# Whole ViT block in raw Bass: patch embedding, grouped-query attention and a top-2 mixture of experts, with hand-written semaphores and engine loops

A Trainium2 kernel in raw Bass, reviewed for correctness before it was run.

## The reference

~~~python
import numpy as np
import jax
import jax.numpy as jnp
def _softmax(x, axis=-1):
    return jax.nn.softmax(x, axis=axis)
def _gelu(x):
    return jax.nn.gelu(x, approximate=True)
def _silu(x):
    return jax.nn.silu(x)
def _sigmoid(x):
    return jax.nn.sigmoid(x)
def _layernorm(x, axis=-1, eps=1e-05):
    m = jnp.mean(x, axis=axis, keepdims=True)
    v = jnp.var(x, axis=axis, keepdims=True)
    return (x - m) / jnp.sqrt(v + eps)
def _scatter_add(tgt, idx, src, axis=0):
    return tgt.at[idx].add(src)
def _segment_sum(src, seg, n):
    return jax.ops.segment_sum(src, seg, n)
kernel_name = 'mk_vit_tower_d1_tok_img1024_r4_2e0b2f'
def setup_inputs(seed: int=0):
    np.random.seed(seed)
    _w = jnp.asarray
    def _rec_inputs():
        import jax
        import jax.numpy as jnp
        _rk = jax.random.key(seed)
        x = -0.00016672 + 0.999947 * jax.random.normal(jax.random.fold_in(_rk, 1), (16, 3, 96, 96), jnp.float32)
        return x
    x = _rec_inputs()
    def _L0_tok_setup():
        import jax, jax.numpy as jnp
        import numpy as np
        B, C, H, Wd = (64, 3, 96, 96)
        PH, PW, D = (16, 16, 256)
        PATCH_DIM = C * PH * PW
        N_TOK = H // PH * (Wd // PW)
        key = jax.random.key(seed)
        k1, k2, k3, k4, k5 = jax.random.split(key, 5)
        x = jax.random.normal(k1, (B, C, H, Wd), dtype=jnp.float32)
        W = jax.random.normal(k2, (D, PATCH_DIM), dtype=jnp.float32) * PATCH_DIM ** (-0.5)
        b = jax.random.normal(k3, (D,), dtype=jnp.float32) * 0.02
        cls_token = jax.random.normal(k4, (1, 1, D), dtype=jnp.float32)
        pos_embedding = jax.random.normal(k5, (1, N_TOK + 1, D), dtype=jnp.float32) * 0.02
        return {'x': x, 'W': W, 'b': b, 'cls_token': cls_token, 'pos_embedding': pos_embedding}
    _L0_tok_all = _L0_tok_setup()
    _L0_tok_in = {k: v for k, v in _L0_tok_all.items() if k in ('W', 'b', 'cls_token', 'pos_embedding')}
    del _L0_tok_all
    def _L0_attn_setup():
        import jax, jax.numpy as jnp
        import numpy as np
        B, S, DIN, DIM = (1, 1024, 256, 256)
        NH, NKV = (16, 4)
        HD = DIM // NH
        GS = NH // NKV
        key = jax.random.key(seed)
        ks = jax.random.split(key, 5)
        def w(k, shape, fan_in):
            return jax.random.normal(k, shape, jnp.float32) * fan_in ** (-0.5)
        return {'x': jax.random.normal(ks[0], (B, S, DIN), jnp.float32), 'wq': w(ks[1], (DIM, DIN), DIN), 'wk': w(ks[2], (NKV * HD, DIN), DIN), 'wv': w(ks[3], (NKV * HD, DIN), DIN), 'wo': w(ks[4], (DIM, DIM), DIM)}
    _L0_attn_all = _L0_attn_setup()
    _L0_attn_in = {k: v for k, v in _L0_attn_all.items() if k in ('wq', 'wk', 'wv', 'wo')}
    del _L0_attn_all
    def _L0_ffn_setup():
        import jax, jax.numpy as jnp
        import numpy as np
        NUM_EXPERTS = 8
        NUM_SELECTED = 2
        EXPERT_CAPACITY = 128
        NUM_GROUPS = 8
        def _routing(xg, w_router):
            G, T, H = xg.shape
            logits = jnp.einsum('gth,he->gte', xg, w_router)
            probs = jax.nn.softmax(logits, axis=-1)
            _gate, idx = jax.lax.top_k(probs, NUM_SELECTED)
            idx_kt = jnp.swapaxes(idx, 1, 2).reshape(G, -1)
            expert_mask = jax.nn.one_hot(idx_kt, NUM_EXPERTS, dtype=jnp.int32)
            priority = jnp.cumsum(expert_mask, axis=1) * expert_mask - 1
            priority = priority.reshape(G, NUM_SELECTED, T, NUM_EXPERTS)
            priority = jnp.swapaxes(priority, 1, 2).max(axis=2)
            dispatch = jax.nn.one_hot(priority, EXPERT_CAPACITY, dtype=xg.dtype)
            combine = probs[..., None] * dispatch
            return (dispatch, combine)
        key = jax.random.key(seed)
        k1, k2, k3, k4 = jax.random.split(key, 4)
        B, S, H, F = (8, 512, 256, 1024)
        return {'x': jax.random.normal(k1, (B, S, H), jnp.float32), 'w_router': jax.random.normal(k2, (H, NUM_EXPERTS), jnp.float32) * 0.02, 'wi': jax.random.normal(k3, (NUM_EXPERTS, H, F), jnp.float32) * 0.02, 'wo': jax.random.normal(k4, (NUM_EXPERTS, F, H), jnp.float32) * 0.02}
    _L0_ffn_all = _L0_ffn_setup()
    _L0_ffn_in = {k: v for k, v in _L0_ffn_all.items() if k in ('w_router', 'wi', 'wo')}
    del _L0_ffn_all
    return {'x': x, 'L0_tok_W': _L0_tok_in['W'], 'L0_tok_b': _L0_tok_in['b'], 'L0_tok_cls_token': _L0_tok_in['cls_token'], 'L0_tok_pos_embedding': _L0_tok_in['pos_embedding'], 'L0_attn_wq': _L0_attn_in['wq'], 'L0_attn_wk': _L0_attn_in['wk'], 'L0_attn_wv': _L0_attn_in['wv'], 'L0_attn_wo': _L0_attn_in['wo'], 'L0_ffn_w_router': _L0_ffn_in['w_router'], 'L0_ffn_wi': _L0_ffn_in['wi'], 'L0_ffn_wo': _L0_ffn_in['wo']}
def reference(x, L0_tok_W, L0_tok_b, L0_tok_cls_token, L0_tok_pos_embedding, L0_attn_wq, L0_attn_wk, L0_attn_wv, L0_attn_wo, L0_ffn_w_router, L0_ffn_wi, L0_ffn_wo):
    import jax
    import jax.numpy as jnp
    def _L0_tok_ref(x, W, b, cls_token, pos_embedding):
        import jax, jax.numpy as jnp
        import numpy as np
        B, C, H, Wd = (64, 3, 96, 96)
        PH, PW, D = (16, 16, 256)
        PATCH_DIM = C * PH * PW
        N_TOK = H // PH * (Wd // PW)
        Bc = x.shape[0]
        nh, nw = (H // PH, Wd // PW)
        patches = x.reshape(Bc, C, nh, PH, nw, PW)
        patches = patches.transpose(0, 2, 4, 1, 3, 5).reshape(Bc, nh * nw, PATCH_DIM)
        tokens = jnp.einsum('bnp,dp->bnd', patches, W) + b
        cls = jnp.broadcast_to(cls_token, (Bc, 1, D))
        tokens = jnp.concatenate([cls, tokens], axis=1)
        return tokens + pos_embedding
    def _L0_attn_ref(x, wq, wk, wv, wo):
        import jax, jax.numpy as jnp
        import numpy as np
        B, S, DIN, DIM = (1, 1024, 256, 256)
        NH, NKV = (16, 4)
        HD = DIM // NH
        GS = NH // NKV
        b, s, _ = x.shape
        q = (x @ wq.T).reshape(b, s, NKV, GS, HD)
        k = (x @ wk.T).reshape(b, s, NKV, HD)
        v = (x @ wv.T).reshape(b, s, NKV, HD)
        scale = jnp.asarray(HD ** 0.5, x.dtype)
        att = jnp.einsum('bsgmd,btgd->bgmst', q, k) / scale
        causal = jnp.triu(jnp.ones((s, s), bool), 1)
        att = jnp.where(causal, -jnp.inf, att)
        att = jax.nn.softmax(att, axis=-1)
        ctx = jnp.einsum('bgmst,btgd->bsgmd', att, v).reshape(b, s, DIM)
        return ctx @ wo.T
    def _L0_ffn_ref(x, w_router, wi, wo):
        import jax, jax.numpy as jnp
        import numpy as np
        NUM_EXPERTS = 8
        NUM_SELECTED = 2
        EXPERT_CAPACITY = 128
        NUM_GROUPS = 8
        def _routing(xg, w_router):
            G, T, H = xg.shape
            logits = jnp.einsum('gth,he->gte', xg, w_router)
            probs = jax.nn.softmax(logits, axis=-1)
            _gate, idx = jax.lax.top_k(probs, NUM_SELECTED)
            idx_kt = jnp.swapaxes(idx, 1, 2).reshape(G, -1)
            expert_mask = jax.nn.one_hot(idx_kt, NUM_EXPERTS, dtype=jnp.int32)
            priority = jnp.cumsum(expert_mask, axis=1) * expert_mask - 1
            priority = priority.reshape(G, NUM_SELECTED, T, NUM_EXPERTS)
            priority = jnp.swapaxes(priority, 1, 2).max(axis=2)
            dispatch = jax.nn.one_hot(priority, EXPERT_CAPACITY, dtype=xg.dtype)
            combine = probs[..., None] * dispatch
            return (dispatch, combine)
        B, S, H = x.shape
        T = B * S // NUM_GROUPS
        xg = x.reshape(NUM_GROUPS, T, H)
        dispatch, combine = _routing(xg, w_router)
        expert_in = jnp.einsum('gth,gtec->gech', xg, dispatch)
        h = jax.nn.gelu(jnp.einsum('gech,ehf->gecf', expert_in, wi))
        expert_out = jnp.einsum('gecf,efh->gech', h, wo)
        out = jnp.einsum('gech,gtec->gth', expert_out, combine)
        return out.reshape(B, S, H)
    h = _L0_tok_ref(x, L0_tok_W, L0_tok_b, L0_tok_cls_token, L0_tok_pos_embedding)
    h = h + _L0_attn_ref(_layernorm(h, axis=-1), L0_attn_wq, L0_attn_wk, L0_attn_wv, L0_attn_wo)
    h = h + _L0_ffn_ref(_layernorm(h, axis=-1), L0_ffn_w_router, L0_ffn_wi, L0_ffn_wo)
    return h
_drawn_inputs = setup_inputs
def setup_inputs(seed=0):
    import zlib
    import numpy as np
    out = dict(_drawn_inputs(seed))
    spreads = {}
    factors = {'L0_tok_pos_embedding': 2.708, 'L0_ffn_w_router': 2.749}
    for name, (base, spread) in spreads.items():
        noise = np.random.default_rng([zlib.crc32(name.encode()), seed]).standard_normal(out[name].shape)
        drawn = base * np.exp(spread * noise) if base else spread * noise
        out[name] = jnp.asarray(drawn.astype(out[name].dtype))
    for name, factor in factors.items():
        out[name] = (out[name] * factor).astype(out[name].dtype)
    return out
~~~

## The kernel

A first version; none has passed the check yet.

The kernel runs the full block in fp32 on one core: patch tokens with position rows, layer norm, causal attention over 16 images of 37 tokens, then an eight-expert top-2 feed-forward. Attention handles two images per step, with block-diagonal K and V so that heads of different groups share one matmul. Tokens are ranked per expert on chip, scattered into 128-row expert tiles in DRAM, run through 17 tiles whose expert index is loaded into a register, and gathered back with their gates. Every ordering between engines is an explicit semaphore, and large SBUF regions are reused between phases so that all expert weights stay resident.

~~~python
from contextlib import ExitStack
import numpy as np
import concourse.bass as bass
from concourse import mybir
F32 = mybir.dt.float32
BF16 = mybir.dt.bfloat16
I32 = mybir.dt.int32
ALU = mybir.AluOpType
ACT = mybir.ActivationFunctionType
AX = mybir.AxisListType
P = 128
B, C, IMG, PATCH, D = 16, 3, 96, 16, 256
GRID = IMG // PATCH
S = GRID * GRID + 1
N = B * S
NC = -(-N // P)
NP = NC * P
LAST = N - (NC - 1) * P
KP = C * PATCH * PATCH // P
KD = D // P
NKV, GS, HD = 4, 4, 16
GT = NKV * S
MS = 2 * S
G2 = 2 * (HD + 1)
IG = 2
NG = B // IG
HALF = N // 2
E, F, TOPK = 8, 1024, 2
FC = F // P
TILES = (N * TOPK + E * (P - 1)) // P
EPS = 1e-5
NEWTON = 4
NEG = -1e30
C_IDENT = 0
C_AMASK = C_IDENT + P
C_GMASK = C_AMASK + GT
C_VMASK = C_GMASK + NKV
C_UPPER = C_VMASK + 2
C_VALID = C_UPPER + P
C_REVERSED = C_VALID + NC
C_TILE = C_REVERSED + E
C_END = C_TILE + TILES
def constants():
    c = np.zeros((P, C_END), np.float32)
    p = np.arange(P)
    c[:, C_IDENT:C_IDENT + P] = np.eye(P)
    c[:, C_AMASK:C_AMASK + GT] = np.where(np.arange(GT)[None] % S > p[:, None] % S, NEG, 0.0)
    c[:, C_GMASK:C_GMASK + NKV] = (p[:, None] % (NKV * HD)) // HD == np.arange(NKV)[None]
    c[:, C_VMASK:C_VMASK + 2] = p[:, None] // S == np.arange(2)[None]
    c[:, C_UPPER:C_UPPER + P] = p[:, None] < p[None]
    c[:, C_VALID:C_VALID + NC] = np.arange(NC)[None] * P + p[:, None] < N
    c[:, C_REVERSED:C_REVERSED + E] = E - np.arange(E)[None]
    c[:, C_TILE:C_TILE + TILES] = np.arange(TILES)[None]
    return c
def position_rows():
    n = np.arange(NP)
    rows = np.zeros((S + 2, NP), np.float32)
    for s in range(S):
        rows[s] = (n % S == s) & (n < N)
    rows[S] = (n % S != 0) & (n < N)
    rows[S + 1] = (n % S == 0) & (n < N)
    return rows
def vit_block(nc, patches, w_tok, bias, cls, pos, wq, wk, wv, wo, w_router, wi, w2, consts, pos_rows, out):
    ctx = ExitStack()
    with ctx:
        def sb(name, shape, dt=F32):
            return ctx.enter_context(nc.sbuf_tensor(name, shape, dt))
        def sem(name):
            return ctx.enter_context(nc.semaphore(name))
        rows_in = nc.dram_tensor("rows_in", [TILES * P, D], F32, kind="Internal").ap()
        rows_out = nc.dram_tensor("rows_out", [TILES * P, D], F32, kind="Internal").ap()
        wi_sb = sb("wi_sb", [P, E * KD * F])
        w2_sb = sb("w2_sb", [P, E * FC * D])
        early = sb("early", [P, KP * NP])
        patches_sb = early[:, :].rearrange("p (k n) -> p k n", n=NP)
        hid = early[:, 0:2 * F].rearrange("p (i k n) -> p i k n", i=2, n=P)
        hidT = early[:, 2 * F:3 * F].rearrange("p (k n) -> p k n", n=P)
        y_sb = early[:, 3 * F:3 * F + 2 * D].rearrange("p (i d) -> p i d", d=D)
        ctxT = early[:, 0:2 * NP].rearrange("p (m n) -> p m n", m=2)
        at = 2 * NP
        prob = early[0:MS, at:at + 4 * IG * GT].rearrange("p (i m g t) -> p i m g t", i=2, m=2, t=S)
        at += 4 * IG * GT
        probT = early[0:MS, at:at + 4 * IG * MS].rearrange("p (b n) -> p b n", b=IG)
        twice = early[:, 2 * NP:2 * NP + KD * B * MS].rearrange("p (k b i s) -> p k b i s", k=KD, b=B, i=2)
        w_tok_sb = sb("w_tok_sb", [P, KP, D])
        x_sb = w_tok_sb[:, 0:2, :]
        x_T = w_tok_sb[:, 2:4, :]
        pos_rows_sb = sb("pos_rows_sb", [S + 2, NP])
        pos_sb = sb("pos_sb", [S + 2, D])
        cst = sb("cst", [P, C_END])
        wq_sb = sb("wq_sb", [P, KD, 2, P])
        wk_sb = sb("wk_sb", [P, KD, 2, NKV * HD])
        wv_sb = sb("wv_sb", [P, KD, NKV * HD])
        wo_sb = sb("wo_sb", [P, 2, D])
        wr_sb = sb("wr_sb", [P, KD, E])
        amask = sb("amask", [P, GT], BF16)
        ident_bf = sb("ident_bf", [P, P], BF16)
        upper_bf = sb("upper_bf", [P, P], BF16)
        ones_bf = sb("ones_bf", [P, P], BF16)
        h = sb("h", [P, NC, D])
        xn = sb("xn", [P, NC, D])
        xnT = sb("xnT", [P, KD, NP])
        stats = sb("stats", [P, NC, 6])
        mv = sb("mv", [P, NC, 2])
        var = sb("var", [P, NC])
        guess = sb("guess", [P, NC], I32)
        newton = sb("newton", [P, NC])
        rstd = sb("rstd", [P, NC])
        middle = sb("middle", [P, B * (MS + GT)])
        qT = middle[:, 0:B * MS].rearrange("p (b m s) -> p b m s", m=2, s=S)
        kbd = middle[:, B * MS:B * (MS + GT)].rearrange("p (b g t) -> p b g t", g=NKV, t=S)
        picked = middle[:, 0:TOPK * NC * D].rearrange("p (c d) -> p c d", d=D)
        vbd = sb("vbd", [MS, B * 2, 2, HD + 1])
        q_st = sb("q_st", [P, 2, IG * MS])
        k_st = sb("k_st", [P, 2, IG * GT])
        top = sb("top", [MS, 2, 2, IG * NKV])
        rsum = sb("rsum", [MS, 4 * NKV])
        ctxn = sb("ctxn", [MS, IG, 2 * NKV * HD])
        zeros = sb("zeros", [P, D])
        lg = sb("lg", [P, NC, E])
        lg2 = sb("lg2", [P, NC, E])
        mx = sb("mx", [P, 2, NC])
        eq = sb("eq", [P, NC, E])
        rv = sb("rv", [P, NC])
        mask = sb("mask", [P, 2, NC, E])
        ex = sb("ex", [P, NC, E])
        den = sb("den", [P, NC])
        gate = sb("gate", [P, 2, NC])
        both = sb("both", [P, NC, E], BF16)
        count = sb("count", [P, NC + 1, E])
        rank = sb("rank", [P, NC, E])
        over = sb("over", [P, E, NC])
        used = sb("used", [P, E])
        ones8 = sb("ones8", [P, E])
        end = sb("end", [P, E])
        start = sb("start", [P, E])
        slot_e = sb("slot_e", [P, NC, E])
        slot_f = sb("slot_f", [P, 2, NC])
        slot = sb("slot", [P, 2, NC], I32)
        le = sb("le", [P, TILES, E])
        eid_f = sb("eid_f", [P, TILES])
        eid = sb("eid", [P, TILES], I32)
        ident = cst[:, C_IDENT:C_IDENT + P]
        ps = ctx.enter_context(nc.psum_tensor("ps", [P, 8, 512], F32))
        pos_in = sem("pos_in")
        patch_in = [sem(f"patch_in{i}") for i in range(KP // 2)]
        const_in = sem("const_in")
        attn_in = sem("attn_in")
        ffn_in = sem("ffn_in")
        cleared = sem("cleared")
        zero_rows = sem("zero_rows")
        const_ready = sem("const_ready")
        tok_done = sem("tok_done")
        h_ready = sem("h_ready")
        xn_ready = sem("xn_ready")
        xnT_done = sem("xnT_done")
        xnT_ready = sem("xnT_ready")
        twice_ready = sem("twice_ready")
        q_done = sem("q_done")
        q_ready = sem("q_ready")
        k_done = sem("k_done")
        k_ready = sem("k_ready")
        v_done = sem("v_done")
        v_ready = sem("v_ready")
        staged = sem("staged")
        s_done = sem("s_done")
        top_ready = sem("top_ready")
        shifted = sem("shifted")
        p_ready = sem("p_ready")
        pT_done = sem("pT_done")
        pT_even = sem("pT_even")
        pT_odd = sem("pT_odd")
        c_done = sem("c_done")
        rsum_ready = sem("rsum_ready")
        ctxn_ready = sem("ctxn_ready")
        cT_done = sem("cT_done")
        ctxT_ready = sem("ctxT_ready")
        wo_done = sem("wo_done")
        xn2_ready = sem("xn2_ready")
        xn2T_done = sem("xn2T_done")
        xn2T_ready = sem("xn2T_ready")
        logits_done = sem("logits_done")
        logit_shift = sem("logit_shift")
        ex_ready = sem("ex_ready")
        both_ready = sem("both_ready")
        count_done = sem("count_done")
        slots_ready = sem("slots_ready")
        eid_ready = sem("eid_ready")
        scattered = sem("scattered")
        x_in = [sem(f"x_in{i}") for i in range(2)]
        xT_done = sem("xT_done")
        xT_ready = sem("xT_ready")
        up_done = sem("up_done")
        hid_ready = sem("hid_ready")
        hT_done = sem("hT_done")
        hT_ready = sem("hT_ready")
        y_done = sem("y_done")
        y_ready = sem("y_ready")
        y_out = [sem(f"y_out{i}") for i in range(2)]
        picked_in = sem("picked_in")
        out_ready = sem("out_ready")
        out_sent = sem("out_sent")
        step = sem("step")
        block = ctx.enter_context(nc.Block())
        @block.sync
        def _(sp):
            sp.dma_start(pos_rows_sb[:, :], pos_rows).then_inc(pos_in, 16)
            sp.dma_start(pos_sb[0:S, :], pos[0, :, :]).then_inc(pos_in, 16)
            sp.dma_start(pos_sb[S:S + 1, :], bias.rearrange("(a d) -> a d", a=1)).then_inc(pos_in, 16)
            sp.dma_start(pos_sb[S + 1:S + 2, :], cls[0, :, :]).then_inc(pos_in, 16)
            for i in range(KP // 2):
                k = slice(2 * i, 2 * i + 2)
                sp.dma_start(w_tok_sb[:, k, :], w_tok[:, k, :]).then_inc(patch_in[i], 16)
                sp.dma_start(patches_sb[:, k, :], patches[:, k, :]).then_inc(patch_in[i], 16)
            sp.dma_start(cst[:, :], consts).then_inc(const_in, 16)
            sp.dma_start(wq_sb[:, :, :, :], wq).then_inc(attn_in, 16)
            for i in range(2):
                sp.dma_start(wk_sb[:, :, i, :], wk).then_inc(attn_in, 16)
            sp.dma_start(wv_sb[:, :, :], wv).then_inc(attn_in, 16)
            sp.dma_start(wo_sb[:, :, :], wo).then_inc(attn_in, 16)
            sp.dma_start(wr_sb[:, :, :], w_router.rearrange("(k p) e -> p k e", p=P)).then_inc(attn_in, 16)
            sp.wait_ge(cleared, 1)
            sp.dma_start(rows_in.rearrange("(t p) d -> p t d", p=P),
                         zeros[:, :].unsqueeze(1).to_broadcast([P, TILES, D])).then_inc(zero_rows, 16)
            for e in range(E):
                sp.dma_start(wi_sb[:, e * KD * F:(e + 1) * KD * F].rearrange("p (k f) -> p k f", f=F),
                             wi[e, :, :].rearrange("(k p) f -> p k f", p=P)).then_inc(ffn_in, 16)
                sp.dma_start(w2_sb[:, e * FC * D:(e + 1) * FC * D],
                             w2[e, :, :].rearrange("(p k) d -> p (k d)", p=P)).then_inc(ffn_in, 16)
            def load(t, i):
                sp.dma_start(x_sb[:, i, :], rows_in[bass.ds(t * P, P), :]).then_inc(x_in[i], 16)
            def store(t, i):
                sp.wait_ge(y_ready, t + 1)
                sp.dma_start(rows_out[bass.ds(t * P, P), :], y_sb[:, i, :]).then_inc(y_out[i], 16)
            sp.wait_ge(scattered, 16 * TOPK * NC)
            load(0, 0)
            load(1, 1)
            with sp.Fori(0, (TILES - 3) // 2) as k:
                for i in range(2):
                    sp.wait_ge(xT_done, 2 * k + i + 1)
                    load(2 * k + i + 2, i)
                    store(2 * k + i, i)
            sp.wait_ge(xT_done, TILES - 2)
            load(TILES - 1, 0)
            for t in range(TILES - 3, TILES):
                store(t, t % 2)
            for c in range(NC):
                n = P if c < NC - 1 else LAST
                sp.wait_ge(out_ready, c + 1)
                sp.dma_start(out[c * P:c * P + n, :], h[0:n, c, :]).then_inc(out_sent, 16)
            sp.wait_ge(out_sent, 16 * NC)
        @block.gpsimd
        def _(pool):
            pool.memset(zeros[:, :], 0.0).then_inc(cleared, 1)
            pool.wait_ge(tok_done, NC)
            pool.memset(ctxT[:, :, N:NP], 0.0).then_inc(cleared, 1)
            def stage(i, par):
                pool.tensor_copy(q_st[:, par, :], qT[:, :, :, :].rearrange("p b m s -> p (b m s)")
                                 [:, bass.ds(i * IG * MS, IG * MS)]).then_inc(staged, 1)
                pool.tensor_copy(k_st[:, par, :], kbd[:, :, :, :].rearrange("p b g t -> p (b g t)")
                                 [:, bass.ds(i * IG * GT, IG * GT)]).then_inc(staged, 1)
            pool.wait_ge(q_ready, 4)
            pool.wait_ge(k_ready, 2 * NKV)
            stage(0, 0)
            stage(1, 1)
            with pool.Fori(0, NG // 2 - 1) as k:
                for i in range(2):
                    pool.wait_ge(s_done, 2 * (2 * k + i + 1))
                    stage(2 * k + i + 2, i)
            pool.wait_ge(zero_rows, 16)
            pool.wait_ge(slots_ready, 1)
            pool.wait_ge(xn2_ready, NC)
            for j in range(TOPK):
                for c in range(NC):
                    n = P if c < NC - 1 else LAST
                    pool.indirect_dma_start(
                        out=rows_in, out_offset=bass.IndirectOffsetOnAxis(ap=slot[0:n, j, c:c + 1], axis=0),
                        in_=xn[0:n, c, :], in_offset=None).then_inc(scattered, 16)
            for i in range(2):
                pool.wait_ge(y_out[i], 16 * ((TILES + 1 - i) // 2))
            for c in range(NC):
                for j in range(TOPK):
                    n = P if c < NC - 1 else LAST
                    pool.indirect_dma_start(
                        out=picked[0:n, c * TOPK + j, :], out_offset=None, in_=rows_out,
                        in_offset=bass.IndirectOffsetOnAxis(ap=slot[0:n, j, c:c + 1], axis=0)
                    ).then_inc(picked_in, 16)
        @block.scalar
        def _(act):
            for c in range(NC):
                act.wait_ge(tok_done, c + 1)
                act.activation(h[:, c, :], ps[:, c, 0:D], ACT.Copy).then_inc(h_ready, 1)
            for c in range(NC):
                act.wait_ge(xnT_done, c + 1)
                act.activation(xnT[:, :, c * P:(c + 1) * P],
                               ps[:, 5 + c % 3, 0:D].rearrange("p (k n) -> p k n", k=KD),
                               ACT.Copy).then_inc(xnT_ready, 1)
            for m in range(2):
                for j in range(2):
                    act.wait_ge(q_done, 2 * m + j + 1)
                    act.activation(qT[:, 8 * j:8 * j + 8, m, :],
                                   ps[:, 2 * m + j, 0:HALF].rearrange("p (b s) -> p b s", s=S),
                                   ACT.Copy).then_inc(q_ready, 1)
            def exps(i, par):
                act.wait_ge(shifted, i + 1)
                act.activation(prob[:, par, :, :, :], prob[:, par, :, :, :], ACT.Exp,
                               scale=HD ** -0.5).then_inc(p_ready, 1)
            def probs_out(i):
                act.wait_ge(pT_done, 2 * i + 1)
                act.activation(probT[:, 0, :], ps[0:MS, 4, 0:4 * MS], ACT.Copy).then_inc(pT_even, 1)
            def context_out(i):
                act.wait_ge(cT_done, i + 1)
                act.activation(
                    ctxT[:, :, bass.ds(i * IG * S, IG * S)].rearrange("p m (b s) -> p b m s", s=S),
                    ps[:, 7, 0:IG * MS].rearrange("p (b m s) -> p b m s", b=IG, m=2),
                    ACT.Copy).then_inc(ctxT_ready, 1)
            exps(0, 0)
            exps(1, 1)
            with act.Fori(0, NG // 2 - 1) as k:
                for i in range(2):
                    probs_out(2 * k + i)
                    context_out(2 * k + i)
                    exps(2 * k + i + 2, i)
            for i in range(NG - 2, NG):
                probs_out(i)
                context_out(i)
            for c in range(NC):
                act.wait_ge(xn2T_done, c + 1)
                act.activation(xnT[:, :, c * P:(c + 1) * P],
                               ps[:, 5 + c % 2, 0:D].rearrange("p (k n) -> p k n", k=KD),
                               ACT.Copy).then_inc(xn2T_ready, 1)
            act.wait_ge(logit_shift, 1)
            act.activation(ex[:, :, :], ex[:, :, :], ACT.Exp).then_inc(ex_ready, 1)
            def hidden(t, i):
                for half in range(2):
                    act.wait_ge(up_done, 2 * t + half + 1)
                    if half == 0 and not (isinstance(t, int) and t < 2):
                        act.wait_ge(hT_done, 2 * (t - 1))
                    act.activation(
                        hid[:, i, :, half * 64:half * 64 + 64].rearrange("p k q -> p q k"),
                        ps[:, half, :].rearrange("p (q k) -> p q k", k=FC),
                        ACT.Gelu_apprx_tanh).then_inc(hid_ready, 1)
            hidden(0, 0)
            hidden(1, 1)
            with act.Fori(0, (TILES - 3) // 2) as k:
                for i in range(2):
                    hidden(2 * k + i + 2, i)
            hidden(TILES - 1, 0)
        @block.vector
        def _(dve):
            steps = [0]
            def chain(ins):
                steps[0] += 1
                ins.then_inc(step, 1)
                dve.wait_ge(step, steps[0])
            dve.memset(ones_bf[:, :], 1.0).then_inc(const_ready, 1)
            dve.memset(ones8[:, :], 1.0).then_inc(const_ready, 1)
            dve.wait_ge(const_in, 16)
            dve.tensor_copy(amask[:, :], cst[:, C_AMASK:C_AMASK + GT]).then_inc(const_ready, 1)
            dve.tensor_copy(ident_bf[:, :], ident).then_inc(const_ready, 1)
            dve.tensor_copy(upper_bf[:, :], cst[:, C_UPPER:C_UPPER + P]).then_inc(const_ready, 1)
            def normalise(ready):
                for c in range(NC):
                    chain(dve.bn_aggr(mv[:, c, :], stats[:, c, :]))
                chain(dve.tensor_scalar(var[:, :], mv[:, :, 1], EPS, None, ALU.add))
                chain(dve.tensor_scalar(guess[:, :], var[:, :].bitcast(I32), 1, None, ALU.logical_shift_right))
                chain(dve.tensor_scalar(rstd[:, :].bitcast(I32), guess[:, :], -1.0, float(0x5F3759DF),
                                        ALU.mult, ALU.add))
                for _ in range(NEWTON):
                    chain(dve.tensor_tensor(newton[:, :], var[:, :], rstd[:, :], ALU.mult))
                    chain(dve.scalar_tensor_tensor(newton[:, :], newton[:, :], -0.5, rstd[:, :],
                                                   ALU.mult, ALU.mult))
                    chain(dve.scalar_tensor_tensor(rstd[:, :], newton[:, :], 1.5, rstd[:, :],
                                                   ALU.add, ALU.mult))
                for c in range(NC):
                    dve.tensor_scalar(xn[:, c, :], h[:, c, :], mv[:, c, 0:1], rstd[:, c:c + 1],
                                      ALU.subtract, ALU.mult).then_inc(ready, 1)
            for c in range(NC):
                dve.wait_ge(h_ready, c + 1)
                chain(dve.bn_stats(stats[:, c, :], h[:, c, :]))
            normalise(xn_ready)
            dve.wait_ge(xnT_ready, NC)
            for i in range(2):
                dve.tensor_copy(twice[:, :, :, i, :],
                                xnT[:, :, 0:N].rearrange("p k (b s) -> p k b s", s=S)).then_inc(twice_ready, 1)
            for j in range(2):
                dve.wait_ge(k_done, j + 1)
                for g in range(NKV):
                    dve.tensor_scalar(kbd[:, 8 * j:8 * j + 8, g, :],
                                      ps[:, 4 + j, 0:HALF].rearrange("p (b t) -> p b t", t=S),
                                      cst[:, C_GMASK + g:C_GMASK + g + 1], None, ALU.mult).then_inc(k_ready, 1)
            vmask = cst[0:MS, C_VMASK:C_VMASK + 2].unsqueeze(1)
            for j in range(2):
                dve.wait_ge(v_done, j + 1)
                dve.tensor_tensor(
                    vbd[:, 16 * j:16 * j + 16, :, 0:HD],
                    ps[0:MS, 6 + j, :].rearrange("p (b g d) -> p b g d", g=2, d=HD),
                    vmask.unsqueeze(3).to_broadcast([MS, 16, 2, HD]), ALU.mult).then_inc(v_ready, 1)
            dve.tensor_copy(vbd[:, :, :, HD], vmask.to_broadcast([MS, 2 * B, 2])).then_inc(v_ready, 1)
            def shift(i, par):
                sc = ps[0:MS, 2 * par:2 * par + 2, 0:IG * GT].rearrange("p m (g t) -> p m g t", t=S)
                dve.wait_ge(s_done, 2 * (i + 1))
                dve.tensor_reduce(top[:, par, :, :], sc, AX.X, ALU.max).then_inc(top_ready, 1)
                dve.wait_ge(top_ready, i + 1)
                if not (isinstance(i, int) and i < 2):
                    dve.wait_ge(pT_done, 2 * (i - 1))
                dve.tensor_tensor(prob[:, par, :, :, :], sc,
                                  top[:, par, :, :].unsqueeze(3).to_broadcast([MS, 2, IG * NKV, S]),
                                  ALU.subtract).then_inc(shifted, 1)
            def probs_out(i):
                dve.wait_ge(pT_done, 2 * i + 2)
                dve.tensor_copy(probT[:, 1, :], ps[0:MS, 5, 0:4 * MS]).then_inc(pT_odd, 1)
            def context(i):
                dve.wait_ge(c_done, i + 1)
                acc = ps[0:MS, 6, 0:IG * 4 * G2].rearrange("p (r d) -> p r d", d=HD + 1)
                dve.reciprocal(rsum[:, :], acc[:, :, HD]).then_inc(rsum_ready, 1)
                dve.wait_ge(rsum_ready, i + 1)
                dve.tensor_tensor(ctxn[:, :, :].rearrange("p b (r d) -> p (b r) d", d=HD), acc[:, :, 0:HD],
                                  rsum[:, :].unsqueeze(2).to_broadcast([MS, 4 * NKV, HD]),
                                  ALU.mult).then_inc(ctxn_ready, 1)
            shift(0, 0)
            shift(1, 1)
            with dve.Fori(0, NG // 2 - 1) as k:
                for i in range(2):
                    probs_out(2 * k + i)
                    context(2 * k + i)
                    shift(2 * k + i + 2, i)
            for i in range(NG - 2, NG):
                probs_out(i)
                context(i)
            for c in range(NC):
                dve.wait_ge(wo_done, c + 1)
                if c == 0:
                    dve.wait_ge(xnT_done, NC)
                chain(dve.tensor_tensor(h[:, c, :], h[:, c, :], ps[:, c, 0:D], ALU.add))
                chain(dve.bn_stats(stats[:, c, :], h[:, c, :]))
            normalise(xn2_ready)
            def over_experts(ap):
                return ap.unsqueeze(2).to_broadcast([P, NC, E])
            rev = cst[:, C_REVERSED:C_REVERSED + E].unsqueeze(1).to_broadcast([P, NC, E])
            def pick(j, src):
                chain(dve.tensor_reduce(mx[:, j, :], src, AX.X, ALU.max))
                chain(dve.tensor_tensor(eq[:, :, :], src, over_experts(mx[:, j, :]), ALU.is_equal))
                chain(dve.tensor_tensor(eq[:, :, :], eq[:, :, :], rev, ALU.mult))
                chain(dve.tensor_reduce(rv[:, :], eq[:, :, :], AX.X, ALU.max))
                chain(dve.tensor_tensor(mask[:, j, :, :], rev, over_experts(rv[:, :]), ALU.is_equal))
            dve.wait_ge(logits_done, 1)
            chain(dve.tensor_copy(lg[:, :, :], ps[:, 7, 0:NC * E].rearrange("p (c e) -> p c e", e=E)))
            pick(0, lg[:, :, :])
            dve.tensor_tensor(ex[:, :, :], lg[:, :, :], over_experts(mx[:, 0, :]),
                              ALU.subtract).then_inc(logit_shift, 1)
            chain(dve.scalar_tensor_tensor(lg2[:, :, :], mask[:, 0, :, :], NEG, lg[:, :, :], ALU.mult, ALU.add))
            pick(1, lg2[:, :, :])
            chain(dve.tensor_tensor(eq[:, :, :], mask[:, 0, :, :], mask[:, 1, :, :], ALU.add))
            dve.tensor_tensor(both[:, :, :], eq[:, :, :], over_experts(cst[:, C_VALID:C_VALID + NC]),
                              ALU.mult).then_inc(both_ready, 1)
            dve.wait_ge(ex_ready, 1)
            chain(dve.tensor_reduce(den[:, :], ex[:, :, :], AX.X, ALU.add))
            chain(dve.reciprocal(den[:, :], den[:, :]))
            for j in range(TOPK):
                chain(dve.tensor_tensor(lg[:, :, :], ex[:, :, :], mask[:, j, :, :], ALU.mult))
                chain(dve.tensor_reduce(gate[:, j, :], lg[:, :, :], AX.X, ALU.add))
                chain(dve.tensor_tensor(gate[:, j, :], gate[:, j, :], den[:, :], ALU.mult))
            dve.wait_ge(count_done, 1)
            chain(dve.memset(count[:, 0, :], 0.0))
            for c in range(NC):
                chain(dve.tensor_tensor(count[:, c + 1, :], count[:, c, :], ps[:, 6, c * E:c * E + E], ALU.add))
            chain(dve.tensor_scalar(over[:, :, :].rearrange("p e c -> p c e"),
                                    cst[:, C_TILE:C_TILE + NC].unsqueeze(2).to_broadcast([P, NC, E]),
                                    float(P), None, ALU.mult))
            chain(dve.tensor_tensor(over[:, :, :], count[:, NC, :].unsqueeze(2).to_broadcast([P, E, NC]),
                                    over[:, :, :], ALU.is_gt))
            chain(dve.tensor_reduce(used[:, :], over[:, :, :], AX.X, ALU.add))
            chain(dve.tensor_tensor_scan(end[:, :], ones8[:, :], used[:, :], 0.0, ALU.mult, ALU.add))
            chain(dve.tensor_tensor(start[:, :], end[:, :], used[:, :], ALU.subtract))
            chain(dve.tensor_tensor(rank[:, :, :], count[:, 0:NC, :],
                                    ps[:, 5, 0:NC * E].rearrange("p (c e) -> p c e", e=E), ALU.add))
            chain(dve.scalar_tensor_tensor(slot_e[:, :, :], start[:, :].unsqueeze(1).to_broadcast([P, NC, E]),
                                           float(P), rank[:, :, :], ALU.mult, ALU.add))
            for j in range(TOPK):
                chain(dve.tensor_tensor(lg2[:, :, :], slot_e[:, :, :], mask[:, j, :, :], ALU.mult))
                chain(dve.tensor_reduce(slot_f[:, j, :], lg2[:, :, :], AX.X, ALU.add))
            dve.tensor_copy(slot[:, :, :], slot_f[:, :, :]).then_inc(slots_ready, 1)
            chain(dve.tensor_tensor(le[:, :, :], end[:, :].unsqueeze(1).to_broadcast([P, TILES, E]),
                                    cst[:, C_TILE:C_TILE + TILES].unsqueeze(2).to_broadcast([P, TILES, E]),
                                    ALU.is_le))
            chain(dve.tensor_reduce(eid_f[:, :], le[:, :, :], AX.X, ALU.add))
            dve.tensor_scalar(eid[:, :], eid_f[:, :], float(E - 1), None, ALU.min).then_inc(eid_ready, 1)
            def rows_T(t, i):
                dve.wait_ge(xT_done, t + 1)
                dve.tensor_copy(x_T[:, i, :], ps[:, 4, 0:D]).then_inc(xT_ready, 1)
            def hidden_T(t):
                for q in range(2):
                    dve.wait_ge(hT_done, 2 * t + q + 1)
                    dve.tensor_copy(hidT[:, 4 * q:4 * q + 4, :],
                                    ps[:, 2 + q, :].rearrange("p (k n) -> p k n", n=P)).then_inc(hT_ready, 1)
            def result(t, i):
                dve.wait_ge(y_done, t + 1)
                if not (isinstance(t, int) and t < 2):
                    dve.wait_ge(y_out[i], 8 * (t - i))
                dve.tensor_copy(y_sb[:, i, :], ps[:, 5, 0:D]).then_inc(y_ready, 1)
            rows_T(0, 0)
            rows_T(1, 1)
            for t in range(2):
                hidden_T(t)
                rows_T(t + 2, t)
                result(t, t)
            with dve.Fori(1, (TILES - 3) // 2) as k:
                for i in range(2):
                    hidden_T(2 * k + i)
                    rows_T(2 * k + i + 2, i)
                    result(2 * k + i, i)
            hidden_T(TILES - 3)
            rows_T(TILES - 1, 0)
            result(TILES - 3, 0)
            for t in range(TILES - 2, TILES):
                hidden_T(t)
                result(t, t % 2)
            for c in range(NC):
                n = P if c < NC - 1 else LAST
                dve.wait_ge(picked_in, 16 * TOPK * (c + 1) if c == NC - 1 else 16 * TOPK * NC)
                chain(dve.scalar_tensor_tensor(h[0:n, c, :], picked[0:n, c * TOPK, :], gate[0:n, 0, c:c + 1],
                                               h[0:n, c, :], ALU.mult, ALU.add))
                dve.scalar_tensor_tensor(h[0:n, c, :], picked[0:n, c * TOPK + 1, :], gate[0:n, 1, c:c + 1],
                                         h[0:n, c, :], ALU.mult, ALU.add).then_inc(out_ready, 1)
        @block.tensor
        def _(pe):
            pe.wait_ge(pos_in, 64)
            for c in range(NC):
                pe.matmul(ps[:, c, 0:D], pos_rows_sb[:, c * P:(c + 1) * P], pos_sb[:, :], start=True, stop=False)
            for k in range(KP):
                if k % 2 == 0:
                    pe.wait_ge(patch_in[k // 2], 32)
                for c in range(NC):
                    mm = pe.matmul(ps[:, c, 0:D], patches_sb[:, k, c * P:(c + 1) * P], w_tok_sb[:, k, :],
                                   start=False, stop=(k == KP - 1))
                    if k == KP - 1:
                        mm.then_inc(tok_done, 1)
            pe.wait_ge(const_in, 16)
            for c in range(NC):
                pe.wait_ge(xn_ready, c + 1)
                if c >= 3:
                    pe.wait_ge(xnT_ready, c - 2)
                for k in range(KD):
                    mm = pe.transpose(ps[:, 5 + c % 3, k * P:(k + 1) * P], xn[:, c, k * P:(k + 1) * P], ident)
                mm.then_inc(xnT_done, 1)
            pe.wait_ge(attn_in, 96)
            pe.wait_ge(xnT_ready, NC)
            pe.wait_ge(h_ready, NC)
            for j in range(2):
                for k in range(KD):
                    mm = pe.matmul(ps[:, 4 + j, 0:HALF], wk_sb[:, k, :, :].rearrange("p i f -> p (i f)"),
                                   xnT[:, k, j * HALF:(j + 1) * HALF], start=(k == 0), stop=(k == KD - 1))
                mm.then_inc(k_done, 1)
            for m in range(2):
                for j in range(2):
                    for k in range(KD):
                        mm = pe.matmul(ps[:, 2 * m + j, 0:HALF], wq_sb[:, k, m, :],
                                       xnT[:, k, j * HALF:(j + 1) * HALF], start=(k == 0), stop=(k == KD - 1))
                    mm.then_inc(q_done, 1)
            pe.wait_ge(twice_ready, 2)
            for b in range(B):
                for k in range(KD):
                    mm = pe.matmul(ps[0:MS, 6 + b // 8, (b % 8) * 64:(b % 8) * 64 + 64],
                                   twice[:, k, b, :, :].rearrange("p i s -> p (i s)"), wv_sb[:, k, :],
                                   start=(k == 0), stop=(k == KD - 1))
                if b % 8 == 7:
                    mm.then_inc(v_done, 1)
            def scores(i, par, m):
                pe.wait_ge(staged, 2 * (i + 1))
                for b in range(IG):
                    dst = ps[0:MS, 2 * par + m, b * GT:(b + 1) * GT]
                    pe.matmul(dst, ident_bf[0:MS, 0:MS], amask[0:MS, :], start=True, stop=False)
                    mm = pe.matmul(dst, q_st[m * 64:m * 64 + 64, par, b * MS:(b + 1) * MS],
                                   k_st[m * 64:m * 64 + 64, par, b * GT:(b + 1) * GT], start=False, stop=True)
                mm.then_inc(s_done, 1)
            def attend(i, par, more):
                pe.wait_ge(p_ready, i + 1)
                if not (isinstance(i, int) and i == 0):
                    pe.wait_ge(pT_even, i)
                    pe.wait_ge(pT_odd, i)
                for b in range(IG):
                    for m in range(2):
                        for g in range(2):
                            n = (2 * m + g) * MS
                            src = prob[:, par, m, b * NKV + 2 * g:b * NKV + 2 * g + 2, :]
                            mm = pe.transpose(ps[0:MS, 4 + b, n:n + MS], src.rearrange("p g t -> p (g t)"),
                                              ident[0:MS, 0:MS])
                    mm.then_inc(pT_done, 1)
                if more:
                    pe.wait_ge(shifted, i + 1)
                    scores(i + 2, par, 0)
                if not (isinstance(i, int) and i == 0):
                    pe.wait_ge(ctxn_ready, i)
                for b in range(IG):
                    pe.wait_ge((pT_even, pT_odd)[b], i + 1)
                    for m in range(2):
                        for g in range(2):
                            r = (b * 2 + m) * 2 + g
                            mm = pe.matmul(ps[0:MS, 6, r * G2:(r + 1) * G2],
                                           probT[:, b, (2 * m + g) * MS:(2 * m + g + 1) * MS],
                                           vbd[:, :, :, :].rearrange("p r g d -> p (r g d)")
                                           [:, bass.ds(((i * IG + b) * 2 + g) * G2, G2)], start=True, stop=True)
                mm.then_inc(c_done, 1)
                if more:
                    scores(i + 2, par, 1)
                pe.wait_ge(ctxn_ready, i + 1)
                if not (isinstance(i, int) and i == 0):
                    pe.wait_ge(ctxT_ready, i)
                for b in range(IG):
                    mm = pe.transpose(ps[:, 7, b * MS:(b + 1) * MS], ctxn[:, b, :], ident[0:MS, 0:MS])
                mm.then_inc(cT_done, 1)
            pe.wait_ge(const_ready, 5)
            pe.wait_ge(v_ready, 3)
            for i in range(2):
                for m in range(2):
                    scores(i, i, m)
            for i in range(2):
                attend(i, i, True)
            with pe.Fori(1, NG // 2 - 1) as k:
                for i in range(2):
                    attend(2 * k + i, i, True)
            for i in range(NG - 2, NG):
                attend(i, i % 2, False)
            pe.wait_ge(ctxT_ready, NG)
            pe.wait_ge(cleared, 2)
            for c in range(NC):
                for m in range(2):
                    mm = pe.matmul(ps[:, c, 0:D], ctxT[:, m, c * P:(c + 1) * P], wo_sb[:, m, :],
                                   start=(m == 0), stop=(m == 1))
                mm.then_inc(wo_done, 1)
            def route(c):
                pe.wait_ge(xn2T_ready, c + 1)
                for k in range(KD):
                    mm = pe.matmul(ps[:, 7, c * E:(c + 1) * E], xnT[:, k, c * P:(c + 1) * P], wr_sb[:, k, :],
                                   start=(k == 0), stop=(k == KD - 1))
                if c == NC - 1:
                    mm.then_inc(logits_done, 1)
            for c in range(NC):
                pe.wait_ge(xn2_ready, c + 1)
                if c >= 2:
                    pe.wait_ge(xn2T_ready, c - 1)
                for k in range(KD):
                    mm = pe.transpose(ps[:, 5 + c % 2, k * P:(k + 1) * P], xn[:, c, k * P:(k + 1) * P], ident)
                mm.then_inc(xn2T_done, 1)
                if c >= 1:
                    route(c - 1)
            route(NC - 1)
            pe.wait_ge(both_ready, 1)
            chosen = both[:, :, :].rearrange("p c e -> p (c e)")
            pe.matmul(ps[:, 5, 0:NC * E], upper_bf[:, :], chosen, start=True, stop=True)
            pe.matmul(ps[:, 6, 0:NC * E], ones_bf[:, :], chosen, start=True, stop=True).then_inc(count_done, 1)
            def expert(t):
                return pe.value_load(eid[0:1, bass.ds(t, 1)], min_val=0, max_val=E - 1)
            def rows_T(t, i, k):
                pe.wait_ge(x_in[i], 16 * k)
                if not (isinstance(t, int) and t == 0):
                    pe.wait_ge(xT_ready, t)
                for q in range(KD):
                    mm = pe.transpose(ps[:, 4, q * P:(q + 1) * P], x_sb[:, i, q * P:(q + 1) * P], ident)
                mm.then_inc(xT_done, 1)
            def up(t, i, e, half):
                if half == 0:
                    pe.wait_ge(xT_ready, t + 1)
                if not (isinstance(t, int) and t == 0):
                    pe.wait_ge(hid_ready, 2 * t - 1 + half)
                for k in range(KD):
                    mm = pe.matmul(ps[:, half, :], x_T[:, i, k * P:(k + 1) * P],
                                   wi_sb[:, bass.ds(e * (KD * F) + k * F + half * 512, 512)],
                                   start=(k == 0), stop=(k == KD - 1))
                mm.then_inc(up_done, 1)
            def hidden_T(t, i):
                pe.wait_ge(hid_ready, 2 * t + 2)
                if not (isinstance(t, int) and t == 0):
                    pe.wait_ge(hT_ready, 2 * t)
                for q in range(2):
                    for k in range(4):
                        mm = pe.transpose(ps[:, 2 + q, k * P:(k + 1) * P], hid[:, i, 4 * q + k, :], ident)
                    mm.then_inc(hT_done, 1)
            def down(t, e):
                if not (isinstance(t, int) and t == 0):
                    pe.wait_ge(y_ready, t)
                for k in range(FC):
                    if k % 4 == 0:
                        pe.wait_ge(hT_ready, 2 * t + 1 + k // 4)
                    mm = pe.matmul(ps[:, 5, 0:D], hidT[:, k, :], w2_sb[:, bass.ds(e * (FC * D) + k * D, D)],
                                   start=(k == 0), stop=(k == FC - 1))
                mm.then_inc(y_done, 1)
            def tile(t, i, k, e, e_next, ahead):
                if e_next is not None:
                    up(t + 1, 1 - i, e_next, 0)
                hidden_T(t, i)
                if ahead:
                    rows_T(t + 2, i, k + 2)
                if e_next is not None:
                    up(t + 1, 1 - i, e_next, 1)
                down(t, e)
            pe.wait_ge(ffn_in, 16 * 2 * E)
            pe.wait_ge(eid_ready, 1)
            rows_T(0, 0, 1)
            rows_T(1, 1, 1)
            first = expert(0)
            for half in range(2):
                up(0, 0, first, half)
            second, third = expert(1), expert(2)
            tile(0, 0, 0, first, second, True)
            tile(1, 1, 0, second, third, True)
            with pe.Fori(1, (TILES - 3) // 2) as k:
                experts = [expert(2 * k + i) for i in range(3)]
                for i in range(2):
                    tile(2 * k + i, i, k, experts[i], experts[i + 1], True)
            k = (TILES - 3) // 2
            last = [expert(2 * k + i) for i in range(3)]
            tile(TILES - 3, 0, k, last[0], last[1], True)
            tile(TILES - 2, 1, k, last[1], last[2], False)
            tile(TILES - 1, 0, k, last[2], None, False)
def kernel(x, L0_tok_W, L0_tok_b, L0_tok_cls_token, L0_tok_pos_embedding, L0_attn_wq, L0_attn_wk, L0_attn_wv,
           L0_attn_wo, L0_ffn_w_router, L0_ffn_wi, L0_ffn_wo):
    import concourse.bacc as bacc
    from concourse.bass_utils import run_bass_kernel_spmd
    def rows(a, *shape):
        return np.ascontiguousarray(a.reshape(shape))
    x, w, wq, wk, wv, wo = (np.asarray(a) for a in (x, L0_tok_W, L0_attn_wq, L0_attn_wk, L0_attn_wv, L0_attn_wo))
    patches = np.zeros((C * PATCH * PATCH, NP), x.dtype)
    patches[:, :N].reshape(-1, B, S)[:, :, 1:] = \
        x.reshape(B, C, GRID, PATCH, GRID, PATCH).transpose(1, 3, 5, 0, 2, 4).reshape(-1, B, S - 1)
    def by_partition(a):
        return np.ascontiguousarray(a.reshape(a.shape[0] // P, P, -1).transpose(1, 0, 2))
    q = wq.T.reshape(D, NKV, 2, 2, HD).transpose(0, 3, 2, 1, 4).reshape(KD, P, 2, P).transpose(1, 0, 2, 3)
    o = wo.T.reshape(NKV, 2, 2, HD, D).transpose(2, 1, 0, 3, 4).reshape(2, P, D).transpose(1, 0, 2)
    arrays = {
        "patches": by_partition(patches), "w_tok": by_partition(w.T), "bias": np.asarray(L0_tok_b),
        "cls": np.asarray(L0_tok_cls_token), "pos": np.asarray(L0_tok_pos_embedding),
        "wq": np.ascontiguousarray(q), "wk": by_partition(wk.T), "wv": by_partition(wv.T),
        "wo": np.ascontiguousarray(o), "w_router": np.asarray(L0_ffn_w_router),
        "wi": np.asarray(L0_ffn_wi), "w2": np.asarray(L0_ffn_wo),
        "consts": constants(), "pos_rows": position_rows(),
    }
    nc = bacc.Bacc("TRN2", target_bir_lowering=False, num_devices=1)
    args = [nc.dram_tensor(f"in_{n}", a.shape, mybir.dt.from_np(a.dtype), kind="ExternalInput").ap()
            for n, a in arrays.items()]
    out = nc.dram_tensor("out", (N, D), F32, kind="ExternalOutput").ap()
    vit_block(nc, *args, out)
    r = run_bass_kernel_spmd(nc, [{f"in_{n}": a for n, a in arrays.items()}], core_ids=[0])
    return r.results[0]["out"].reshape(B, S, D)
~~~

## The check

The check is the build for the chip, then a run in the instruction-level simulator with its race detector on. The run must end, and the outputs must be finite and agree with the reference within bounds. The ways it can end:

A. it passes
B. a data race: two accesses to the same memory (SBUF, PSUM or DRAM) that nothing orders, a PSUM bank conflict among them
C. a semaphore race: a wait that different increments can meet, or an increment or clear that is not ordered with a wait and can change what the wait sees
D. deadlock or hang: instructions wait on each other for ever, whether the build finds the cycle, the simulator stops, or the run times out
E. NaN or inf turns up in an output or on the way
F. wrong values: finite, but they differ from the reference by more than the check allows
G. a read of memory that was never written or still holds another tile's data, or an access out of bounds
H. the build refuses the kernel: no space, an operand or instruction that the hardware rules do not allow, or a check of the builder such as low-precision accumulation
I. the chip stops the program with an error

## The review, before the run

Sizes: N=592, NC=5, LAST=80, MS=74, GT=148, NG=8, TILES=17.

**Space.** The SBUF tensors add up to about 207.4 kB per partition, against roughly 208 KiB (213 kB) usable. It is tight but fits. `ps` is all eight PSUM banks. 63 semaphores are used.

**Token phase.** Five groups are open at once, in banks 0–4, one bank each. Padding columns of `patches` and `pos_rows` are zero, so rows 592–639 are defined. The K matmuls overwrite bank 4 only after `pe.wait_ge(h_ready, NC)`. Transposes rotate banks 5–7 with `xnT_ready, c - 2`, which is correct.

**Aliases in `early` and `middle`.**
- `twice` (1280–3648) is written after `xnT_ready`, so the patch matmuls are over.
- `prob` overlays `twice`, but its first write waits for `s_done`, which PE raises after the V matmuls.
- The `ctxT` tail memset waits for `tok_done, NC`, and PE waits for `cleared, 2`.
- `hid`, `hidT` and `y_sb` come after the `wo` matmuls.
- `picked` overwrites `qT` and `kbd` only after all `y_out`.

**Attention counts.** `staged` rises 2 per step and `s_done` 2 per step, always in step order. Restaging waits for `2 * (2k+i+1)`, when both halves of the step that used that slot are done. `prob[par]` is rewritten after `pT_done >= 2*(i-1)`, which is step i-2. `probT` and `ctxn` have single buffers, but PE's own order covers them. Trips: DVE, ACT and Pool loop k=0..2; PE does 0 and 1, then k=1..2, then 6 and 7. All cover 8 steps. No cycle: `scores(i+2, par, 1)` precedes the wait for `ctxn_ready, i + 1`, so `shift(i+2)` can always start.

**PSUM sharing.** Scores use banks 0–3 (DVE reads), 4 goes to ACT, 5 and 6 to DVE, 7 to ACT. The Trainium skill's PSUM page says a starting matmul clears written bits for the whole bank. Groups sharing a bank (V, scores, context, logits) run one after another, so no partial sum is lost.

**Layouts.** `wq` is permuted to (lo, hi, g, d) and `wo` to the matching (hi, g, d) by lo. `w2` uses f = p*8+k, and ACT writes `hid` as "p k q -> p q k" with f = half*512 + q*8 + k, so they agree.

**Expert loop.** Bank reuse: `hid_ready >= 2t-1+half`, `hT_ready >= 2t`, `xT_ready >= t` and `y_ready >= t` each name the preceding tile. `x_in[i]` is waited at 16*(k+2) for tile 2k+i+2; tile 16 needs 9 loads, and 9 are issued. `y_out[i] >= 8*(t-i)` counts exactly the earlier stores of that parity, each finished before the next starts. Final waits are 9 and 8 stores. SP issues `load(t+2)` before `store(t)`, so PE is not starved.

**Routing.** Used tiles cannot exceed (1184+1016)//128 = 17. Each expert gets at most 74 tokens of a group, so the reference's capacity of 128 drops nothing. Ties take the lowest index. Integers stay far below 2^24.

**DVE read-after-write.** Dependent statistics go through `chain`, or through `top_ready` and `rsum_ready`. DMA groups are waited at full totals. The odd expression for `picked_in` is 160 on both branches.

**Uninitialised reads and numerics.** `rows_in` is zeroed before the scatter (`zero_rows`), and every row of `rows_out` is stored. The mask is -1e30, finite in bf16, and exp gives 0. Four Newton steps reach fp32 accuracy.

**Least trust.** The ten `indirect_dma_start` scatters into `rows_in` have no order among them. The Trainium skill's DMA page says one queue does not order them. Safety rests on slots being distinct: `upper_bf` gives an exclusive rank, a token's two experts differ, and `start * 128` separates experts. The rows are therefore disjoint, and only a detector that takes the whole `rows_in` operand would object. Second is the build: register-indexed `value_load` on PE and many register expressions in one loop. A near tie between second and third expert could flip a token, but that is unlikely.

Chances: A 62, B 11, C 3, D 4, E 2, F 6, G 3, H 8, I 1.

Forecast: A

## The result

The version passed the check.

## Why

The pass shows that the build, the run, the race detector and the values were all accepted. No earlier version and no run with a part removed is shown, so every slip named below was not run. What follows is counted from the code.

**Loads and stores share one in-order queue.** On PE, `tile` calls `rows_T(t + 2, i, k + 2)` before `down(t, e)`. On SP, the loop issues `load(2 * k + i + 2, i)` before `store(2 * k + i, i)`, and `store` begins with `sp.wait_ge(y_ready, t + 1)`.

With those two SP lines swapped, SP would wait for `y_ready` of tile t. That needs `down(t)`, which stands behind `rows_T(t + 2)` on PE, and `rows_T(t + 2)` waits for the load still behind SP's wait. That would be a deadlock. As written, the load of tile t+2 stands behind the wait for `xT_done` of tile t and behind no store later than tile t-1's, and PE issues the transposes of tile t and `down(t-1)` before it reaches `tile(t)`.

**One DMA semaphore per slot.** `y_out` and `x_in` are split by parity. `dve.wait_ge(y_out[i], 8 * (t - i))` gives 16 for tiles 2 and 3 and 32 for tiles 4 and 5, which is exactly the earlier stores of that parity. The next store of a parity waits for `y_ready`, which DVE raises only after that wait, so two stores never fill the same count. Pool's final waits are 144 and 128, for 9 even and 8 odd tiles.

**Buffers reused in the expert loop.** `up` waits for `hid_ready >= 2 * t - 1 + half`, which is the previous tile's GELU of the same bank. For half 0, one less would let PE write that bank while ACT reads it. For half 1 the previous tile's `hidden_T` on PE has already waited for the same count. `hidT` has one copy and no wait of its own. DVE's order protects it: `result` of tile t-1 waits for `y_done`, so `down(t-1)` has finished before `hidden_T(t)` writes.

**Attention.** `probT` and `ctxn` also have one copy. ACT and DVE write step i+1 only after PE signals of step i+1, and PE issues those after its reads of step i. `act.wait_ge(pT_done, 2 * i + 1)` and DVE's `2 * i + 2` separate the two halves. Restaging `q_st` waits for both score halves of the step that used the slot.

**Shared storage.** `twice` covers `early` columns 1280 to 3648, and `prob` and `probT` lie inside that range. `prob` is first written after `s_done`, which PE raises after the V matmuls. `probT` is written later still, after `pT_done`.

**Scatters.** Ten scatters into `rows_in` are in flight with no order between them. The matmul over `upper_bf` gives an exclusive rank within a chunk, `count` adds the chunks before it, a token's two experts differ, and `start` times 128 separates experts, so the target rows are distinct. An inclusive rank would shift every slot by one. The rows would still be distinct, but the last row of an expert holding exactly a multiple of 128 rows would land in the tile after its own, which in general runs with another expert's weights. SP waits for all 160 counts of `scattered` before it reads.

**Numbers.** The Newton seed subtracts an integer from `float(0x5F3759DF)`, far above the range where fp32 holds integers exactly. Only the starting guess is rounded, and four steps repair it.

The evidence does not show how finely the detector compares scatter addresses. It does not show the error margin, or how close any token's second and third expert came to a tie.

## On a chip

No run on a chip is shown. The Trainium skill's page "ScalarE: Activation LUTs" gives `Exp` a generation budget of 400 ULP; the text above does not say whether the simulator's `Exp` and GELU carry the chip's errors. In the code those errors reach the attention weights, the gates and the hidden values, and the attention output feeds the router, so a close choice between experts could differ on a chip.

## The review in hindsight

The forecast was right. What decided it was the counting: `x_in`, `y_out`, `hid_ready` and `pT_done` were each set against a named earlier tile or step, and the DRAM scatters were closed by showing that the slots are distinct.

One reason was misplaced. The review says "No cycle: `scores(i+2, par, 1)` precedes the wait for `ctxn_ready, i + 1`, so `shift(i+2)` can always start." That order is not what prevents a cycle. `ctxn_ready` for step i comes from `context(i)`, which stands before `shift(i+2)` on DVE and, apart from DVE's own `rsum_ready`, waits for `c_done`, which PE raises before that point. PE could issue those scores after the wait and still not deadlock.

An order that does prevent one, in the expert loop, was given one sentence: "SP issues `load(t+2)` before `store(t)`, so PE is not starved." Reversed, it is a deadlock, because `rows_T(t + 2)` precedes `down(t)` in `tile`.

"Integers stay far below 2^24" is true of the routing. The reciprocal-square-root seed is outside that claim; the review says that four Newton steps reach fp32 accuracy but does not name the rounding of the seed that they absorb.

## What to carry to other kernels

When one in-order queue issues both loads and stores, write the consumer's order beside it and check that no load stands behind a store which needs that load. For a buffer with one copy and no wait of its own, find the earlier wait on the writing engine that proves the last reader finished, and name the step. Give each in-flight DMA slot its own semaphore, or wait only for the total of a group. When scatters run unordered, prove the indices distinct from the rank arithmetic.
